# A change to a kernel

A Trainium2 kernel in Tile for eight cores. Each change is traced through the code before it is run; then its result is given, and at the end why.

## The kernel

This version passes the check below.

~~~python
from concourse import mybir
import concourse.bass as bass
BF = mybir.dt.bfloat16
F32 = mybir.dt.float32
I32 = mybir.dt.int32
ALU = mybir.AluOpType
AF = mybir.ActivationFunctionType
ET = mybir.EngineType
AX = mybir.AxisListType.X
EPS = 1e-5
ALL = [list(range(8))]
LNEXP = "natural_log_exp_and_others"
GELU = "gelu_and_others"
def input_shard_spec():
    r = ("core_a", "core_b", "hbm")
    return {
        "x": (r, None, None, None),
        "L0_ffn_Wg": (r, None, None),
        "L0_ffn_Wu": (r, None, None),
        "L0_ffn_Wd": (r, None, None),
    }
def kernel(tc, ins, outs):
    nc = tc.nc
    with tc.sbuf_pool(name="sb", bufs=1) as sb, tc.psum_pool(name="ps", bufs=1) as ps:
        with tc.manual_schedule(engines={ET.PE, ET.Activation, ET.DVE}):
            body(tc, nc, sb, ps, ins, outs)
def body(tc, nc, sb, ps, ins, outs):
    V, A, G, T = nc.vector, nc.scalar, nc.gpsimd, nc.tensor
    def ap(n):
        h = ins[n]
        return h[tuple(slice(None) for _ in h.shape)]
    def t(shape, dt, name):
        return sb.tile(shape, dt, name=name)
    cnt = [0]
    cur = []
    def open_m(name, bufs):
        cm = tc.psum_pool(name=name, bufs=1)
        cur[:] = [cm, cm.__enter__(), bufs]
    def close_m():
        cur[0].__exit__(None, None, None)
    def pm(name):
        cnt[0] += 1
        return cur[1].tile([128, 512], F32, name=f"{name}{cnt[0]}", tag="m", bufs=cur[2])
    open_m("ma", 5)
    def ptw():
        cnt[0] += 1
        return ps.tile([128, 1024], BF, name=f"tw{cnt[0]}", tag="tw", bufs=1)
    def pw():
        cnt[0] += 1
        return ps.tile([128, 1024], BF, name=f"w{cnt[0]}", tag="w", bufs=2)
    def mm(out, lhsT, rhs, start, stop):
        return T.matmul(out, lhsT=lhsT, rhs=rhs, start=start, stop=stop, skip_group_check=True)
    def act(out, in_, func, **kw):
        return A.activation(out=out, in_=in_, func=func, **kw)
    A.preload_act_table_set(LNEXP)
    wz = t([128, 512], BF, "wz")
    V.memset(wz[:], 0.0)
    def warm(n, tag="tw"):
        cnt[0] += 1
        d = ps.tile([128, 512], F32, name=f"warm{cnt[0]}", tag=tag, bufs=1 if tag == "tw" else 2)
        for _ in range(n):
            mm(d[:], wz[:, 0:128], wz[:], True, True)
    def keep(z, n):
        for _ in range(n):
            mm(z[:], wz[:, 0:128], wz[:], False, False)
    idt = t([128, 128], BF, "idt")
    G.memset(idt[:], 0.0)
    G.affine_select(out=idt[:], in_=idt[:], pattern=[[-1, 128]], compare_op=ALU.not_equal, fill=1.0, base=0, channel_multiplier=1)
    Pm = t([39, 148], BF, "Pm")
    G.memset(Pm[:], 0.0)
    G.affine_select(out=Pm[:, 0:144], in_=Pm[:, 0:144], pattern=[[0, 4], [-1, 36]], compare_op=ALU.not_equal, fill=1.0, base=-1, channel_multiplier=1)
    G.affine_select(out=Pm[:, 0:144], in_=Pm[:, 0:144], pattern=[[0, 144]], compare_op=ALU.not_equal, fill=1.0, base=-37, channel_multiplier=1)
    G.affine_select(out=Pm[:, 144:148], in_=Pm[:, 144:148], pattern=[[0, 4]], compare_op=ALU.not_equal, fill=1.0, base=0, channel_multiplier=1)
    G.affine_select(out=Pm[:, 144:148], in_=Pm[:, 144:148], pattern=[[0, 4]], compare_op=ALU.not_equal, fill=1.0, base=-38, channel_multiplier=1)
    ones1 = t([1, 160], BF, "ones1")
    V.memset(ones1[:], 1.0)
    epst = t([128, 2], F32, "epst")
    V.memset(epst[:, 0:1], EPS)
    V.memset(epst[:, 1:2], EPS * EPS)
    def nat(name):
        return sb.tile([128, 4096], BF, name=name, tag=name[:3], bufs=1)
    xr = t([72, 16, 96], BF, "xr")
    nc.sync.dma_start(out=xr[:].rearrange("k p w -> k (p w)"), in_=ap("x").rearrange("b c (g p) w -> (b c g) (p w)", g=6))
    Wn = t([128, 2, 768], BF, "Wn")
    nc.sync.dma_start(out=Wn[:], in_=ap("L0_tok_W").rearrange("(h d) k -> d h k", h=2))
    ld = lambda out, in_: nc.sync.dma_start(out=out, in_=in_)
    posb = t([39, 256], BF, "posb")
    ld(posb[0:37, :], ap("L0_tok_pos_embedding")[0])
    ld(posb[37:38, :], ap("L0_tok_b").unsqueeze(0))
    ld(posb[38:39, :], ap("L0_tok_class_token")[0])
    qkvn = t([128, 3, 2, 256], BF, "qkvn")
    bqkv = t([1, 768], BF, "bqkv")
    for i, n in enumerate("qkv"):
        ld(qkvn[:, i], ap(f"L0_attn_{n}_w").rearrange("(h d) k -> d h k", h=2))
    for i, n in enumerate("qkv"):
        ld(bqkv[0:1, i * 256:i * 256 + 256], ap(f"L0_attn_{n}_b").unsqueeze(0))
    lnv = t([8, 128], BF, "lnv")
    for i, n in enumerate(["ln1_w", "ln1_b", "ln2_w", "ln2_b"]):
        ld(lnv[2 * i:2 * i + 2, :], ap("L0_attn_" + n).rearrange("(h d) -> h d", h=2))
    on = t([128, 2, 256], BF, "on")
    ld(on[:], ap("L0_attn_o_w").rearrange("(h d) k -> d h k", h=2))
    fcn = sb.tile([128, 8, 256], BF, name="fcn", tag="fcn", bufs=1)
    ld(fcn[:], ap("L0_attn_fc_w").rearrange("(c d) k -> d c k", d=128))
    pjn = sb.tile([128, 2, 1024], BF, name="pjn", tag="pjn", bufs=1)
    ld(pjn[:], ap("L0_attn_proj_w").rearrange("(h d) k -> d h k", h=2))
    ob = t([1, 256], BF, "ob")
    ld(ob[:], ap("L0_attn_o_b").unsqueeze(0))
    fcb = t([1, 1024], BF, "fcb")
    ld(fcb[:], ap("L0_attn_fc_b").unsqueeze(0))
    pjb = t([1, 256], BF, "pjb")
    ld(pjb[:], ap("L0_attn_proj_b").unsqueeze(0))
    gan = t([16, 256], BF, "gan")
    ld(gan[:], ap("L0_ffn_gate_w"))
    Wgt, Wut = nat("Wgn"), nat("Wun")
    Wgn = Wgt[:].rearrange("p (e c k) -> p e c k", e=2, c=8)
    Wun = Wut[:].rearrange("p (e c k) -> p e c k", e=2, c=8)
    Wdn = t([128, 2, 2, 1024], BF, "Wdn")
    Sgn = t([128, 4, 256], BF, "Sgn")
    Sun = t([128, 4, 256], BF, "Sun")
    Sdn = t([128, 2, 512], BF, "Sdn")
    for e in range(2):
        nc.sync.dma_start(out=Wgn[:, e], in_=ap("L0_ffn_Wg")[e].rearrange("(c d) k -> d c k", d=128))
        nc.sync.dma_start(out=Wun[:, e], in_=ap("L0_ffn_Wu")[e].rearrange("(c d) k -> d c k", d=128))
    nc.sync.dma_start(out=Sgn[:], in_=ap("L0_ffn_Sg").rearrange("(c d) k -> d c k", d=128))
    nc.sync.dma_start(out=Sun[:], in_=ap("L0_ffn_Su").rearrange("(c d) k -> d c k", d=128))
    nc.sync.dma_start(out=Sdn[:], in_=ap("L0_ffn_Sd").rearrange("(h d) k -> d h k", h=2))
    for e in range(2):
        nc.sync.dma_start(out=Wdn[:, e], in_=ap("L0_ffn_Wd")[e].rearrange("(h d) k -> d h k", h=2))
    units = []
    def evac(i, out, in_):
        if i % 2 == 0:
            V.tensor_copy(out=out, in_=in_)
        else:
            A.copy(out=out, in_=in_)
    def queue(dst, blocks):
        for k in range(0, len(blocks), 4):
            units.append((dst, k * 128, blocks[k:k + 4]))
    def pmb():
        cnt[0] += 1
        return cur[1].tile([128, 1024], BF, name=f"mw{cnt[0]}", tag="m", bufs=cur[2])
    def bg_pe(n=2, pool=pw):
        pt = pool()
        todo = [units.pop(0) for _ in range(n)]
        for j, src in enumerate(b for u in todo for b in u[2]):
            T.transpose(pt[:, j * 128:j * 128 + 128], src, idt[:])
        return pt, todo
    def bg_ev(eng, work):
        pt, todo = work
        assert all(u[0] is todo[0][0] for u in todo)
        k, n = todo[0][1], 512 * len(todo)
        evac(eng, todo[0][0][:, k:k + n], pt[:, 0:n])
    def bg(eng, n=2):
        bg_ev(eng, bg_pe(n))
    woT = t([128, 2, 256], BF, "woT")
    fcT = t([128, 8, 2, 128], BF, "fcT")
    pjT = t([128, 8, 256], BF, "pjT")
    WgT = t([128, 2, 8, 2, 128], BF, "WgT")
    WuT = t([128, 2, 8, 2, 128], BF, "WuT")
    WdT = t([128, 2, 8, 256], BF, "WdT")
    SgT = t([128, 4, 2, 128], BF, "SgT")
    SuT = t([128, 4, 2, 128], BF, "SuT")
    SdT = t([128, 4, 256], BF, "SdT")
    queue(fcT[:].rearrange("p c k n -> p (c k n)"), [fcn[:, c, kh * 128:kh * 128 + 128] for c in range(8) for kh in range(2)])
    queue(woT[:].rearrange("p k n -> p (k n)"), [on[:, dh, kh * 128:kh * 128 + 128] for kh in range(2) for dh in range(2)])
    queue(pjT[:].rearrange("p c d -> p (c d)"), [pjn[:, dh, c * 128:c * 128 + 128] for c in range(8) for dh in range(2)])
    for e in range(2):
        for dst, src in ((WgT, Wgn), (WuT, Wun)):
            queue(dst[:, e].rearrange("p c k n -> p (c k n)"), [src[:, e, c, kh * 128:kh * 128 + 128] for c in range(8) for kh in range(2)])
    queue(SgT[:].rearrange("p c k n -> p (c k n)"), [Sgn[:, c, kh * 128:kh * 128 + 128] for c in range(4) for kh in range(2)])
    queue(SuT[:].rearrange("p c k n -> p (c k n)"), [Sun[:, c, kh * 128:kh * 128 + 128] for c in range(4) for kh in range(2)])
    queue(SdT[:].rearrange("p c d -> p (c d)"), [Sdn[:, dh, c * 128:c * 128 + 128] for c in range(4) for dh in range(2)])
    for e in range(2):
        queue(WdT[:, e].rearrange("p c d -> p (c d)"), [Wdn[:, e, dh, c * 128:c * 128 + 128] for c in range(8) for dh in range(2)])
    warm(6)
    xo = t([72, 6, 16, 16], BF, "xo")
    xrv = xr[:].rearrange("k p (g q) -> k g p q", g=6)
    V.tensor_copy(out=xo[:, :, 0:8], in_=xrv[:, :, 0:8])
    A.copy(out=xo[:, 2:6, 8:16], in_=xrv[:, 2:6, 8:16])
    V.tensor_copy(out=xo[:, 0:2, 8:16], in_=xrv[:, 0:2, 8:16])
    xs = t([128, 2, 3, 148], BF, "xs")
    WT = t([128, 6, 256], BF, "WT")
    for ph in range(2):
        pt = pw()
        for g in range(6):
            T.transpose(pt[:, g * 72:g * 72 + 72], xo[:, g, 8 * ph:8 * ph + 8].rearrange("k p q -> k (p q)"), idt[0:72, 0:72])
        for c in range(3):
            evac(ph + c, xs[:, ph, c, 0:144].rearrange("p (b h g) -> p b h g", b=4, h=6),
                 pt[:, 0:432].rearrange("p (g b c h) -> p c b h g", g=6, b=4, c=3)[:, c])
    for i in range(3):
        pt = cur[1].tile([128, 1024], BF, name=f"wt{i}", tag="m", bufs=5)
        for j in range(2):
            for h in range(2):
                T.transpose(pt[:, j * 256 + h * 128:j * 256 + h * 128 + 128], Wn[:, h, (2 * i + j) * 128:(2 * i + j) * 128 + 128], idt[:])
        evac(i, WT[:, 2 * i:2 * i + 2].rearrange("p k d -> p (k d)"), pt[:, 0:512])
    wt4 = cur[1].tile([128, 1024], BF, name="wt4", tag="m", bufs=5)
    h0p = [pm("h0")[0:74, 0:256] for _ in range(2)]
    for g in range(2):
        mm(h0p[g], Pm[:, g * 74:g * 74 + 74], posb[:], True, False)
        n = 74 if g == 0 else 70
        for k in range(6):
            mm(h0p[g][0:n], xs[:, k % 2, k // 2, g * 74:g * 74 + n], WT[:, k], False, k == 5)
    wqkv = t([128, 2, 768], BF, "wqkv")
    wtl = []
    for i in range(3):
        pt = pw() if i < 2 else wt4
        wtl.append(pt)
        for kh in range(2):
            for dh in range(2):
                T.transpose(pt[:, kh * 256 + dh * 128:kh * 256 + dh * 128 + 128], qkvn[:, i, dh, kh * 128:kh * 128 + 128], idt[:])
    zA, zB = pm("zA"), pm("zB")
    pt = ptw()
    T.transpose(pt[:, 0:8], lnv[:], idt[0:8, 0:8])
    mm(zA[:], ones1[:, 0:128], bqkv[:, 0:512], True, False)
    for j in range(4):
        mm(zB[32 * j:32 * j + 32, :], ones1[:, 128:160], bqkv[:, 256:768], True, False)
    def stats(src, name):
        st = t([74, 2, 6], F32, name + "st")
        mv = t([74, 2, 2], F32, name + "mv")
        return st, mv
    def stat(src, st, mv, g):
        V.bn_stats(out=st[:, g], in_=src[g] if isinstance(src, list) else src[:, g])
        V.bn_aggr(out=mv[:, g], in_=st[:, g])
    lt = t([74, 2], F32, "lt")
    def rstd(mv, r, g, scale=1.0, bias=0):
        act(lt[:, g:g + 1], mv[:, g, 1:2], AF.Ln, scale=scale, bias=epst[0:74, bias:bias + 1])
        return act(r[:, g:g + 1], lt[:, g:g + 1], AF.Exp, scale=-0.5)
    def add_ln(x, a, b, st, mv, r):
        for g in range(2):
            V.tensor_tensor(out=x[:, g], in0=a[:, g], in1=b[g], op=ALU.add)
        for g in range(2):
            V.bn_stats(out=st[:, g], in_=x[:, g])
        for g in range(2):
            V.bn_aggr(out=mv[:, g], in_=st[:, g])
        act(lt[:], mv[:, :, 1], AF.Ln, scale=1.0, bias=epst[0:74, 0:1])
        act(r[:], lt[:], AF.Exp, scale=-0.5)
    st1, mv1 = stats(h0p, "l1")
    r1, r1x = t([74, 2], F32, "r1"), t([74, 2], F32, "r1x")
    xn = t([74, 2, 256], BF, "xn")
    h0 = t([74, 2, 256], F32, "h0")
    x1 = t([74, 2, 256], F32, "x1")
    for g in range(2):
        stat(h0p, st1, mv1, g)
        rstd(mv1, r1, g, 1.0 + EPS, 1)
    lnT = t([128, 8], F32, "lnT")
    V.tensor_copy(out=lnT[:], in_=pt[:, 0:8])
    def wq(i, eng):
        evac(eng, wqkv[:, :, i * 256:i * 256 + 256], wtl[i][:, 0:512].rearrange("p (k d) -> p k d", k=2))
    for g in range(2):
        V.tensor_scalar(out=xn[:, g], in0=h0p[g], scalar1=mv1[:, g, 0:1], scalar2=r1[:, g:g + 1], op0=ALU.subtract, op1=ALU.mult)
    wq(2, 1)
    wq(0, 1)
    wq(1, 1)
    keep(zA, 2)
    def featmajor(src, dst, wi, vonly=False):
        pt = ptw()
        for g in range(2):
            for kh in range(2):
                T.transpose(pt[:, kh * 148 + g * 74:kh * 148 + g * 74 + 74], src[:, g, kh * 128:kh * 128 + 128], idt[0:74, 0:74])
        for kh in range(2):
            s = pt[:, kh * 148:kh * 148 + 148]
            d = dst[:, kh, 0:148]
            if wi is None:
                if kh == 0:
                    V.tensor_copy(out=dst[:, :, 0:148], in_=pt[:, 0:296].rearrange("p (k n) -> p k n", k=2))
            elif kh == 0 or vonly:
                V.tensor_scalar(out=d, in0=s, scalar1=lnT[:, wi + kh:wi + kh + 1], scalar2=lnT[:, wi + 2 + kh:wi + 3 + kh], op0=ALU.mult, op1=ALU.add)
            else:
                act(d, s, AF.Identity, scale=lnT[:, wi + 1:wi + 2], bias=lnT[:, wi + 3:wi + 4])
    xnT = t([128, 2, 160], BF, "xnT")
    G.memset(xnT[:, :, 148:160], 0.0)
    featmajor(xn, xnT, 0, True)
    zV = pm("zV")
    mm(zV[:, 0:256], ones1[:, 0:128], bqkv[:, 512:768], True, False)
    for j in range(4):
        mm(zV[32 * j:32 * j + 32, 256:320], ones1[:, 128:160], bqkv[:, 64 * j:64 * j + 64], False, False)
    bg(0)
    for kh in range(2):
        mm(zA[:], xnT[:, kh, 0:128], wqkv[:, kh, 0:512], False, kh == 1)
    for kh in range(2):
        for j in range(4):
            mm(zB[32 * j:32 * j + 32, :], xnT[:, kh, 128:160], wqkv[:, kh, 256:768], False, kh == 1)
    for kh in range(2):
        mm(zV[:, 0:256], xnT[:, kh, 0:128], wqkv[:, kh, 512:768], False, kh == 1)
    for kh in range(2):
        for j in range(4):
            mm(zV[32 * j:32 * j + 32, 256:320], xnT[:, kh, 128:160], wqkv[:, kh, 64 * j:64 * j + 64], False, kh == 1)
    def phi_exp(z, n, name):
        e = t([128, n], BF, name + "e")
        act(e[:], z, AF.Exp)
        return e
    def phi_min(e):
        V.tensor_scalar(out=e[:], in0=e[:], scalar1=1.0, scalar2=None, op0=ALU.min)
    def phi(z, e, n, name):
        r = t([128, n], BF, name)
        V.scalar_tensor_tensor(out=r[:], in0=z, scalar=1.0, in1=e[:], op0=ALU.add, op1=ALU.max)
        return r
    vA = t([128, 17, 16], BF, "vA")
    vB = t([128, 17, 16], BF, "vB")
    G.memset(vA[:, 16, :], 1.0)
    G.memset(vB[:, 16, :], 1.0)
    eA = phi_exp(zA[:], 512, "qkA")
    ekB = phi_exp(zB[:, 0:256], 256, "kB")
    eqB = phi_exp(zV[:, 256:320], 64, "qB")
    A.copy(out=vA[:, 0:16, :], in_=zV[:, 0:256].rearrange("p (h e) -> p e h", h=16))
    A.copy(out=vB[:, 0:16, :], in_=zB[:, 256:512].rearrange("p (h e) -> p e h", h=16))
    bg(1)
    for g in range(2):
        A.copy(out=h0[:, g], in_=h0p[g])
    w1 = bg_pe(1)
    w2 = bg_pe(2, ptw)
    phi_min(eA)
    phi_min(ekB)
    qkA = phi(zA[:], eA, 512, "qkA")
    phi_min(eqB)
    jobs = [(qkA[:, 64 * c:64 * c + 64], qkA[:, 256:512], vA, V) for c in range(4)]
    prs, p2s, Sbs = {}, {}, {}
    def prod1(n):
        q, k, v, E = jobs[n]
        pr = sb.tile([128, 4, 16, 16], BF, name=f"pr{n}", tag="pr", bufs=5)
        E.tensor_tensor(out=pr[:], in0=q.rearrange("p (h d) -> p h d", h=4).unsqueeze(2).to_broadcast([128, 4, 16, 16]),
                        in1=k.rearrange("p (h d) -> p h d", h=16).unsqueeze(1).to_broadcast([128, 4, 16, 16]), op=ALU.mult)
        prs[n] = pr
    def sum1(n, S):
        for d in range(16):
            mm(S, idt[:], prs[n][:].rearrange("p h g d -> p (h g) d")[:, :, d], d == 0, d == 15)
        Sb = t([128, 4, 16], BF, f"Sb{n}")
        A.copy(out=Sb[:].rearrange("p h g -> p (h g)"), in_=S)
        Sbs[n] = Sb
    def prod2(n):
        q, k, v, E = jobs[n]
        p2 = sb.tile([128, 4, 17, 16], BF, name=f"p2{n}", tag="p2", bufs=5)
        E.tensor_tensor(out=p2[:], in0=Sbs[n][:].unsqueeze(2).to_broadcast([128, 4, 17, 16]),
                        in1=v[:].unsqueeze(1).to_broadcast([128, 4, 17, 16]), op=ALU.mult)
        p2s[n] = p2
    atA = t([128, 256], BF, "atA")
    atB = t([128, 64], BF, "atB")
    NDs = []
    def sum2(n):
        ND = pm("ND")
        NDs.append(ND)
        for d in range(16):
            mm(ND[:, 0:68], idt[:], p2s[n][:].rearrange("p h e g -> p (h e) g")[:, :, d], d == 0, d == 15)
    def norm(n):
        ndv = NDs[n][:, 0:68].rearrange("p (h e) -> p h e", e=17)
        rc = t([128, 4], F32, f"rc{n}")
        V.reciprocal(out=rc[:], in_=ndv[:, :, 16])
        at = atA[:, 64 * n:64 * n + 64] if n < 4 else atB[:]
        V.tensor_tensor(out=at.rearrange("p (h e) -> p h e", e=16), in0=ndv[:, :, 0:16], in1=rc[:].unsqueeze(2).to_broadcast([128, 4, 16]), op=ALU.mult)
    prod1(0)
    kB = phi(zB[:, 0:256], ekB, 256, "kB")
    qB = phi(zV[:, 256:320], eqB, 64, "qB")
    jobs.append((qB[:], kB[:], vB, G))
    prod1(4)
    sum1(0, pm("S")[:, 0:64])
    bg_ev(1, w1)
    w3 = bg_pe()
    prod1(1)
    prod1(2)
    sum1(1, pm("S")[:, 0:64])
    bg_ev(1, w3)
    prod2(0)
    prod1(3)
    sum1(2, pm("S")[:, 0:64])
    w3 = bg_pe()
    prod2(1)
    sum1(4, pm("S")[:, 0:64])
    prod2(4)
    sum1(3, pm("S")[:, 0:64])
    for g in range(2):
        rstd(mv1, r1x, g)
    for g in range(2):
        G.tensor_scalar(out=x1[:, g], in0=h0[:, g], scalar1=mv1[:, g, 0:1], scalar2=r1x[:, g:g + 1], op0=ALU.subtract, op1=ALU.mult)
    bg_ev(1, w2)
    prod2(2)
    prod2(3)
    bg_ev(0, w3)
    sum2(0)
    w4 = bg_pe()
    norm(0)
    sum2(1)
    bg_ev(1, w4)
    norm(1)
    w5 = bg_pe()
    sum2(2)
    bg_ev(0, w5)
    norm(2)
    sum2(3)
    norm(3)
    op = [pm("op")[0:74, 0:256] for _ in range(2)]
    sum2(4)
    norm(4)
    aT = t([128, 2, 148], BF, "aT")
    pt = ptw()
    for kh in range(2):
        T.transpose(pt[:, kh * 128:kh * 128 + 128], atA[:, kh * 128:kh * 128 + 128], idt[:])
    mm(op[0], ones1[:, 0:74], ob[:], True, False)
    V.tensor_copy(out=aT[:, :, 0:128], in_=pt[:, 0:256].rearrange("p (k n) -> p k n", k=2))
    ptb = pw()
    T.transpose(ptb[0:64, 0:128], atB[:], idt[:])
    T.transpose(ptb[64:128, 0:128], atB[:], idt[:])
    mm(op[1], ones1[:, 0:74], ob[:], True, False)
    for kh in range(2):
        mm(op[0], aT[:, kh, 0:74], woT[:, kh], False, kh == 1)
    bv = ptb[:, 0:128].rearrange("p (a b n) -> p a b n", a=2, b=2)
    V.tensor_copy(out=aT[0:64, :, 128:148], in_=bv[0:64, :, 0, 0:20])
    V.tensor_copy(out=aT[64:128, :, 128:148], in_=bv[64:128, :, 1, 0:20])
    x2 = t([74, 2, 256], F32, "x2")
    st2, mv2 = stats(x2, "l2")
    r2 = t([74, 2], F32, "r2")
    xn2 = t([74, 2, 256], BF, "xn2")
    for kh in range(2):
        mm(op[1], aT[:, kh, 74:148], woT[:, kh], False, kh == 1)
    works = [bg_pe(), bg_pe()]
    warm(1)
    z = [pm("z") for _ in range(3)]
    zg_ = ((0, 3), (3, 6), (6, 8))
    gaT = t([128, 2, 16], BF, "gaT")
    pt = ptw()
    for kh in range(2):
        T.transpose(pt[:, kh * 16:kh * 16 + 16], gan[:, kh * 128:kh * 128 + 128], idt[0:16, 0:16])
    for i, (c0, c1) in enumerate(zg_):
        for c in range(c0, c1):
            mm(z[i][:, (c - c0) * 148:(c - c0) * 148 + 148], fcb[:, c * 128:c * 128 + 128], ones1[:, 0:148], c == c0, False)
    add_ln(x2, x1, op, st2, mv2, r2)
    V.tensor_copy(out=gaT[:].rearrange("p k e -> p (k e)"), in_=pt[:, 0:32])
    A.preload_act_table_set(GELU)
    bg_ev(1, works[0])
    for g in range(2):
        V.tensor_scalar(out=xn2[:, g], in0=x2[:, g], scalar1=mv2[:, g, 0:1], scalar2=r2[:, g:g + 1], op0=ALU.subtract, op1=ALU.mult)
    hx = t([74, 2, 256], F32, "hx")
    G.tensor_tensor(out=hx[:], in0=h0[:], in1=x2[:], op=ALU.add)
    warm(3)
    xn2T = t([128, 2, 148], BF, "xn2T")
    featmajor(xn2, xn2T, 4, True)
    bg_ev(0, works[1])
    gT = t([128, 8, 148], BF, "gT")
    sel = t([4, 128], BF, "sel")
    G.memset(sel[:], 0.0)
    for b in (0, -2):
        G.affine_select(out=sel[:], in_=sel[:], pattern=[[-1, 2], [0, 64]], compare_op=ALU.not_equal, fill=1.0, base=b, channel_multiplier=1)
    blk = t([128, 128], BF, "blk")
    G.memset(blk[:], 0.0)
    G.memset(blk[0:64, 0:64], 1.0)
    G.memset(blk[64:128, 64:128], 1.0)
    ji = t([128, 1], I32, "ji")
    G.iota(ji[0:64], pattern=[[0, 1]], base=0, channel_multiplier=1)
    G.iota(ji[64:128], pattern=[[0, 1]], base=0, channel_multiplier=1)
    jf = t([128, 1], F32, "jf")
    V.tensor_copy(out=jf[:], in_=ji[:])
    th0 = t([128, 1], F32, "th0")
    de = t([128, 1], F32, "de")
    ti = t([128, 1], I32, "ti")
    V.tensor_scalar(out=ti[:], in0=ji[:], scalar1=24, scalar2=1 << 23, op0=ALU.logical_shift_left, op1=ALU.bitwise_or)
    V.tensor_scalar(out=th0[:], in0=ti[:].bitcast(F32), scalar1=1.0, scalar2=None, op0=ALU.mult)
    nz = t([128, 1], F32, "nz")
    V.tensor_scalar(out=nz[:], in0=jf[:], scalar1=0.5, scalar2=None, op0=ALU.is_gt)
    V.tensor_tensor(out=th0[:], in0=th0[:], in1=nz[:], op=ALU.mult)
    n1 = t([128, 1], F32, "n1")
    V.tensor_scalar(out=n1[:], in0=jf[:], scalar1=1.5, scalar2=-0.25, op0=ALU.is_gt, op1=ALU.mult)
    V.tensor_scalar(out=n1[:], in0=n1[:], scalar1=1.0, scalar2=None, op0=ALU.add)
    V.tensor_tensor(out=de[:], in0=th0[:], in1=n1[:], op=ALU.mult)
    dB = t([128, 4, 128], BF, "dB")
    V.tensor_scalar(out=dB[:, 0], in0=blk[:], scalar1=de[:], scalar2=None, op0=ALU.mult)
    W2 = t([128, 4, 2], BF, "W2")
    for i in range(1, 4):
        V.tensor_scalar(out=dB[:, i], in0=blk[:], scalar1=3.0 / 64 ** i, scalar2=None, op0=ALU.mult)
    for i in range(4):
        V.tensor_copy(out=W2[:, i], in_=dB[:, i, 0:128:64])
    cj = t([128, 4], F32, "cj")
    base = 1.0
    cfin = 1.0 - sum(3.0 / 64 ** i for i in range(1, 4))
    for i in range(1, 4):
        V.tensor_scalar(out=cj[:, i:i + 1], in0=jf[:], scalar1=3.0 / 64 ** i, scalar2=1.0 - sum(3.0 / 64 ** q for q in range(1, i)), op0=ALU.mult, op1=ALU.add)
    id4 = idt[0:4, 0:4]
    onesb = t([128, 128], BF, "onesb")
    G.memset(onesb[:], 1.0)
    tri = t([128, 128], BF, "tri")
    G.memset(tri[:], 1.0)
    G.affine_select(out=tri[:], in_=tri[:], pattern=[[1, 128]], compare_op=ALU.is_ge, fill=0.0, base=0, channel_multiplier=-1)
    ioi = t([128, 148], I32, "ioi")
    G.iota(ioi[:], pattern=[[1, 148]], base=1, channel_multiplier=0)
    iob = t([128, 148], BF, "iob")
    G.tensor_copy(out=iob[:], in_=ioi[:])
    selc = t([18, 9, 2, 64], BF, "selc")
    G.memset(selc[:], 0.0)
    G.affine_select(out=selc[:].rearrange("p c e j -> p (c e) j"), in_=selc[:].rearrange("p c e j -> p (c e) j"), pattern=[[-1, 18], [0, 64]], compare_op=ALU.not_equal, fill=1.0, base=0, channel_multiplier=1)
    selq = t([4, 2, 64], BF, "selq")
    G.memset(selq[:], 0.0)
    for b in (0, -2):
        G.affine_select(out=selq[:, :, 21], in_=selq[:, :, 21], pattern=[[-1, 2]], compare_op=ALU.not_equal, fill=1.0, base=b, channel_multiplier=1)
    is1 = t([128, 1], F32, "is1")
    G.memset(is1[0:64], 0.0)
    G.memset(is1[64:128], 1.0)
    jp = t([128, 3], F32, "jp")
    for q in range(3):
        V.tensor_scalar(out=jp[:, q:q + 1], in0=jf[:], scalar1=float(64 * q + 1), scalar2=None, op0=ALU.add)
    for i, (c0, c1) in enumerate(zg_):
        for c in range(c0, c1):
            o = z[i][:, (c - c0) * 148:(c - c0) * 148 + 148]
            for kh in range(2):
                mm(o, fcT[:, c, kh], xn2T[:, kh], False, kh == 1)
        act(gT[:, c0:c1].rearrange("p c n -> p (c n)"), z[i][:, 0:(c1 - c0) * 148], AF.Gelu)
    A.preload_act_table_set(LNEXP)
    pp = [pm("pp")[0:74, 0:256] for _ in range(2)]
    for g in range(2):
        mm(pp[g], ones1[:, 0:74], pjb[:], True, False)
    for cs in ((0, 1, 2), (3, 4, 5), (6, 7)):
        for g in range(2):
            for c in cs:
                mm(pp[g], gT[:, c, g * 74:g * 74 + 74], pjT[:, c], False, c == 7)
    works = [bg_pe(), bg_pe(), bg_pe(2, pmb)]
    h1 = t([74, 2, 256], F32, "h1")
    h1b = t([74, 2, 256], BF, "h1b")
    st3, mv3 = stats(h1, "l3")
    r3 = t([74, 2], F32, "r3")
    hn = t([74, 2, 256], BF, "hn")
    warm(1)
    add_ln(h1, hx, pp, st3, mv3, r3)
    for w_ in works[:2]:
        bg_ev(1, w_)
    wk3 = works[2]
    G.tensor_copy(out=h1b[:], in_=h1[:])
    for g in range(2):
        V.tensor_scalar(out=hn[:, g], in0=h1[:, g], scalar1=mv3[:, g, 0:1], scalar2=r3[:, g:g + 1], op0=ALU.subtract, op1=ALU.mult)
    hna = t([128, 9, 256], BF, "hna")
    with tc.collective(replica_groups=ALL, shared_outs=[hna[:]], sems=1) as cc:
        (s,) = cc.sems
        k = cc.remote_dma_broadcast_einops(hna[0:74, 0:8, :], hn[:, 0, :], remote_sem=s, repeat="R p f -> S p R f")
        k = cc.remote_dma_broadcast_einops(hna[74:128, 0:8, :], hn[0:54, 1, :], remote_sem=s, repeat="R p f -> S p R f")
        k = cc.remote_dma_broadcast_einops(hna[:, 8, :], hn[54:70, 1, :], remote_sem=s, repeat="R p f -> S (R p) f")
        cc.wait_inc(s, 48, acquire=[hna[:]])
    hnT = t([128, 2, 148], BF, "hnT")
    featmajor(hn, hnT, None, True)
    work = bg_pe()
    lg = pm("lg")[0:74, 0:32].rearrange("p (g e) -> p g e", g=2)
    for g in range(2):
        for kh in range(2):
            mm(lg[:, g], hnT[:, kh, g * 74:g * 74 + 74], gaT[:, kh], kh == 0, kh == 1)
    nmx = t([74, 2], F32, "nmx")
    V.tensor_reduce(out=nmx[:], in_=lg, axis=AX, op=ALU.max, negate=True)
    bg_ev(0, work)
    warm(4)
    ex = t([74, 2, 16], F32, "ex")
    sm = t([74, 2], F32, "sm")
    for g in range(2):
        act(ex[:, g], lg[:, g], AF.Exp, bias=nmx[:, g:g + 1], accum_out=sm[:, g:g + 1])
    bg_ev(1, wk3)
    V.reciprocal(out=sm[:], in_=sm[:])
    wt = t([74, 2, 8, 2, 2], BF, "wt")
    hi = wt[:, :, :, 0, :]
    lo_ = wt[:, :, :, 1, :]
    exv = ex[:].rearrange("p g (s e) -> p g s e", e=2)
    V.tensor_tensor(out=hi, in0=exv, in1=sm[:].unsqueeze(2).unsqueeze(3).to_broadcast([74, 2, 8, 2]), op=ALU.mult)
    for g in range(2):
        V.scalar_tensor_tensor(out=lo_[:, g], in0=exv[:, g], scalar=sm[:, g:g + 1], in1=hi[:, g], op0=ALU.mult, op1=ALU.subtract)
    bg(1)
    pt = ptw()
    for g in range(2):
        T.transpose(pt[0:32, g * 74:g * 74 + 74], wt[:, g].rearrange("p s t e -> p (s t e)"), idt[0:74, 0:74])
    wT = t([32, 148], BF, "wT")
    V.tensor_copy(out=wT[:], in_=pt[0:32, 0:148])
    key = t([4, 8, 148], BF, "key")
    with tc.collective(replica_groups=ALL, shared_outs=[key[:]], sems=1) as cc:
        (s,) = cc.sems
        cc.remote_dma_broadcast_einops(key[:], wT[:], remote_sem=s, rearrange="R (S q) n -> S q R n")
        cc.wait_inc(s, 16, acquire=[key[:]])
    bg(1)
    warm(2)
    close_m()
    open_m("mb", 1)
    La, Lb = (cur[1].tile([128, 1024], F32, name=n) for n in ("La", "Lb"))
    for i, l in enumerate((La, Lb)):
        mm(l[:, 0:512], sel[:], key[:, 4 * i:4 * i + 4, 0:128], True, True)
        mm(l[:, 512:592], sel[:], key[:, 4 * i:4 * i + 4, 128:148], True, True)
    klo = t([4, 8, 16], BF, "klo")
    G.tensor_copy(out=klo[:], in_=key[:, :, 128:144])
    kt = pm("kt")
    kv = kt[:, 0:36].rearrange("p (c q) -> p c q", q=4)
    ktb = t([128, 9, 4], BF, "ktb")
    ktf = t([128, 9, 2], F32, "ktf")
    KP = 148.0 - 592 / 2.0
    junk1 = t([128, 592], BF, "junk1")
    junk2 = t([128, 592], BF, "junk2")
    msk = t([128, 4], BF, "msk")
    lo = t([128, 1], F32, "lo")
    lo2 = t([128, 2], F32, "lo2")
    sp, sp2 = kt[:, 128:144], kt[:, 64:66]
    tcur = th0
    for it in range(4):
        cd = t([128, 1], F32, f"cd{it}")
        ca = t([128, 1], F32, f"ca{it}")
        V.tensor_scalar(out=junk1[:], in0=La[:, 0:592], scalar1=tcur[:], scalar2=KP, op0=ALU.is_ge, op1=ALU.subtract, accum_out=cd[:])
        if it == 0:
            for c in range(9):
                lhs = key[:, c, 0:128] if c < 8 else klo[:].rearrange("p r i -> p (r i)")
                mm(kv[:, c], lhs, id4, True, True)
        work = bg_pe()
        warm(2 if it in (1, 2) else 1)
        act(junk2[:], Lb[:, 0:592], AF.Sign, scale=-1.0, bias=tcur[:], accum_out=ca[:])
        if it == 0:
            A.copy(out=ktb[:], in_=kv)
            G.tensor_tensor(out=ktf[:], in0=ktb[:, :, 0:2], in1=ktb[:, :, 2:4], op=ALU.add)
        if it == 3:
            A.preload_act_table_set(GELU)
        bg_ev(1, work)
        if it == 3:
            warm(2)
        V.scalar_tensor_tensor(out=msk[:, it:it + 1], in0=ca[:], scalar=-0.5, in1=cd[:], op0=ALU.mult, op1=ALU.is_ge)
        tn = t([128, 1], F32, f"tn{it}")
        if it == 0:
            mm(sp[:, 0:1], dB[:, 0], msk[:, 0:1], True, True)
            mm(sp2, msk[:, 0:1].to_broadcast([128, 128]), W2[:, 0], True, True)
            V.tensor_copy(out=lo[:], in_=sp[:, 0:1])
            V.tensor_tensor(out=tn[:], in0=cj[:, 1:2], in1=lo[:], op=ALU.mult)
            V.tensor_copy(out=lo2[:], in_=sp2)
        elif it < 3:
            for i in range(1, it + 1):
                mm(sp[:, it:it + 1], dB[:, i], msk[:, i:i + 1], i == 1, i == it)
            V.tensor_scalar(out=tn[:], in0=sp[:, it:it + 1], scalar1=cj[:, it + 1:it + 2], scalar2=lo[:], op0=ALU.add, op1=ALU.mult)
        tcur = tn
    for i in range(1, 4):
        mm(sp[:, 10:12], msk[:, i:i + 1].to_broadcast([128, 128]), W2[:, i], i == 1, i == 3)
    warm(2)
    thr = t([128, 2], F32, "thr")
    V.scalar_tensor_tensor(out=thr[:], in0=sp[:, 10:12], scalar=cfin, in1=lo2[:], op0=ALU.add, op1=ALU.mult)
    mk = t([128, 10, 2], BF, "mk")
    G.memset(mk[:, 9], 0.0)
    V.tensor_tensor(out=mk[:, 0:9], in0=ktf[:], in1=thr[:].unsqueeze(1).to_broadcast([128, 9, 2]), op=ALU.is_ge)
    close_m()
    open_m("mc", 5)
    pin = pm("pin")
    pv = pin[:, 0:20].rearrange("p (c e) -> p c e", e=2)
    mm(pin[:, 0:20], tri[:], mk[:].rearrange("p c e -> p (c e)"), True, False)
    for s_ in range(1, 10):
        mm(pv[:, s_:10], onesb[:], mk[:, 0:10 - s_], False, s_ == 9)
    warm(2)
    pos = t([128, 18], BF, "pos")
    V.tensor_tensor(out=pos[:], in0=pin[:, 0:18], in1=mk[:, 0:9].rearrange("p c e -> p (c e)"), op=ALU.mult)
    posd = t([128, 18, 2], BF, "posd")
    V.tensor_copy(out=posd[:], in_=pos[:].unsqueeze(2).to_broadcast([128, 18, 2]))
    ncl = t([128, 2], F32, "ncl")
    pt = ptw()
    T.transpose(pt[0:18, 0:128], pos[:], idt[:])
    oh = nat("Wgn_oh")[:, 0:2664].rearrange("p (c j) -> p c j", c=18)
    def onehot(c0, c1):
        n = c1 - c0
        V.tensor_tensor(out=oh[:, c0:c1].rearrange("p c (a b) -> p c a b", b=2),
                        in0=iob[:].rearrange("p (a b) -> p a b", b=2).unsqueeze(1).to_broadcast([128, n, 74, 2]),
                        in1=posd[:, c0:c1].unsqueeze(2).to_broadcast([128, n, 74, 2]), op=ALU.is_equal)
    onehot(0, 4)
    posT = t([18, 128], BF, "posT")
    A.copy(out=posT[:], in_=pt[0:18, 0:128])
    A.copy(out=ncl[:], in_=pin[:, 18:20])
    for c0, c1 in ((4, 8), (8, 13), (13, 18)):
        onehot(c0, c1)
    ga = [pm("ga"), pm("ga")]
    def gather(kh, c):
        mm(ga[kh][:, 0:296], hna[:, c, kh * 128:kh * 128 + 128], oh[:, 2 * c:2 * c + 2].rearrange("p e j -> p (e j)"), c == 0, c == 8)
    for c0, c1 in ((0, 2), (2, 4), (4, 6), (6, 9)):
        for kh in range(2):
            for c in range(c0, c1):
                gather(kh, c)
    pra, prb, prc = [ps.tile([128, 512], F32, name="pr" + k, tag=g_, bufs=n_) for k, g_, n_ in (("a", "tw", 1), ("b", "w", 2), ("c", "w", 2))]
    posr = t([128, 1184], BF, "posr")
    def posrow(o, c0, c1):
        for c in range(c0, c1):
            mm(o[:, (c - c0) * 128:(c - c0) * 128 + 128], selc[:, c].rearrange("p e j -> p (e j)"), posT[:], True, True)
    nt = t([128, 1], F32, "nt")
    G.tensor_tensor(out=nt[:], in0=ncl[:, 1:2], in1=ncl[:, 0:1], op=ALU.subtract)
    G.tensor_tensor(out=nt[:], in0=nt[:], in1=is1[:], op=ALU.mult)
    G.tensor_tensor(out=nt[:], in0=nt[:], in1=ncl[:, 0:1], op=ALU.add)
    G.tensor_scalar(out=nt[:], in0=nt[:], scalar1=-1.0, scalar2=148.0, op0=ALU.mult, op1=ALU.add)
    ohT = nat("Wun_ohT")[:, 0:3552].rearrange("p (q n) -> p q n", q=3)
    xg = t([128, 2, 2, 150], BF, "xg")
    G.memset(xg[:, :, :, 148], 0.0)
    for e in range(2):
        G.tensor_copy(out=xg[:, :, e, 149], in_=hnT[:, :, 144])
    posrow(pra, 0, 4)
    V.tensor_copy(out=xg[:, 0, :, 0:148], in_=ga[0][:, 0:296].rearrange("p (e j) -> p e j", e=2))
    A.copy(out=xg[:, 1, :, 0:148], in_=ga[1][:, 0:296].rearrange("p (e j) -> p e j", e=2))
    hT = t([128, 2, 8, 192], BF, "hT")
    def side_pe(i):
        if i == 0:
            posrow(prb, 4, 8)
            posrow(prc, 8, 9)
        if i == 1:
            for e in range(2):
                for c in range(9):
                    mm(wsp[:, 2 * e:2 * e + 2], oh[:, 2 * c + e, 0:128], ktb[:, c, e:4:2], c == 0 and e == 0, c == 8)
    def side_ev(i):
        if i == 0:
            A.copy(out=posr[:, 0:512], in_=pra[:])
            V.tensor_copy(out=posr[:, 1024:1152], in_=prc[:, 0:128])
            V.tensor_scalar(out=posr[:, 1152:1184], in0=iob[:, 0:32], scalar1=nt[:], scalar2=150.0, op0=ALU.is_le, op1=ALU.mult)
        if i == 1:
            A.copy(out=posr[:, 512:1024], in_=prb[:])
        if 2 <= i < 5:
            V.tensor_scalar(out=ohT[:, i - 2], in0=posr[:], scalar1=jp[:, i - 2:i - 1], scalar2=None, op0=ALU.is_equal)
    G.memset(hT[:, :, :, 150:192], 0.0)
    for e in range(2):
        for c0, c1 in ((0, 3), (3, 6), (6, 8)):
            n = (c1 - c0) * 150
            zg, zu = pm("zg"), pm("zu")
            for z, w in ((zg, WgT), (zu, WuT)):
                for c in range(c0, c1):
                    for kh in range(2):
                        mm(z[:, (c - c0) * 150:(c - c0) * 150 + 150], w[:, e, c, kh], xg[:, kh, e], kh == 0, kh == 1)
            i = e * 3 + c0 // 3
            if i == 1:
                wsp = ps.tile([128, 512], F32, name="wsp", tag="tw", bufs=1)
            side_pe(i)
            gl = sb.tile([128, 450], BF, name=f"gl{e}{c0}", tag="gl", bufs=3)
            act(gl[:, 0:n], zg[:, 0:n], AF.Gelu)
            V.tensor_tensor(out=hT[:, e, c0:c1, 0:150], in0=gl[:, 0:n].rearrange("p (c n) -> p c n", n=150), in1=zu[:, 0:n].rearrange("p (c n) -> p c n", n=150), op=ALU.mult)
            side_ev(i)
    for e in range(2):
        mm(wsp[64 * e:64 * e + 64, 4:5], selq[:, e], key[:, 0, 144:145], False, False)
        mm(wsp[64 * e:64 * e + 64, 5:6], onesb[0:1, 0:64], idt[0:1, 1:2], False, False)
        for c in range(9):
            mm(wsp[64 * e:64 * e + 20, 4:6], oh[:, 2 * c + e, 128:148], ktb[:, c, e:4:2], False, c == 8)
    ws = t([128, 6], F32, "ws")
    V.tensor_copy(out=ws[:], in_=wsp[:, 0:6])
    wsel = t([128, 3], F32, "wsel")
    for e in range(2):
        for q in range(2):
            V.tensor_tensor(out=wsel[64 * e:64 * e + 64, q:q + 1], in0=ws[64 * q:64 * q + 64, 2 * e:2 * e + 1], in1=ws[64 * q:64 * q + 64, 2 * e + 1:2 * e + 2], op=ALU.add)
    V.tensor_tensor(out=wsel[:, 2:3], in0=ws[:, 4:5], in1=ws[:, 5:6], op=ALU.add)
    eo = t([128, 3, 256], BF, "eo")
    for q, (j0, m) in enumerate(((0, 64), (64, 64), (128, 64))):
        eop = pm("eop")
        for c in range(8):
            for e in range(2):
                mm(eop[64 * e:64 * e + m, 0:256], hT[:, e, c, j0:j0 + m], WdT[:, e, c], c == 0, c == 7)
        V.tensor_scalar(out=eo[:, q], in0=eop[:, 0:256], scalar1=wsel[:, q:q + 1], scalar2=None, op0=ALU.mult)
    hsT = t([128, 4, 148], BF, "hsT")
    def shared(c0):
        zg, zu = pm("sg"), pm("su")
        for z, w in ((zg, SgT), (zu, SuT)):
            for c in range(c0, c0 + 2):
                for kh in range(2):
                    mm(z[:, (c - c0) * 148:(c - c0) * 148 + 148], w[:, c, kh], hnT[:, kh], kh == 0, kh == 1)
        gs = sb.tile([128, 450], BF, name=f"gs{c0}", tag="gl", bufs=3)
        act(gs[:, 0:296], zg[:, 0:296], AF.Gelu)
        V.tensor_tensor(out=hsT[:, c0:c0 + 2].rearrange("p c n -> p (c n)"), in0=gs[:, 0:296], in1=zu[:, 0:296], op=ALU.mult)
    shared(0)
    part = t([128, 2, 8, 128], BF, "part")
    partB = t([128, 256], BF, "partB")
    partC = t([32, 256], BF, "partC")
    for h in range(2):
        for c in (0, 4):
            sc = pm("sc")
            for b in range(4):
                for q in range(3):
                    mm(sc[:, b * 128:b * 128 + 128], ohT[:, q, (c + b) * 128:(c + b) * 128 + 128], eo[:, q, 128 * h:128 * h + 128], q == 0, q == 2)
            evac(c // 4, part[:, h, c:c + 4].rearrange("p c d -> p (c d)"), sc[:])
    sc = pm("sc")
    for q in range(3):
        mm(sc[:, 0:256], ohT[:, q, 1024:1152], eo[:, q], q == 0, q == 2)
    mm(sc[0:32, 256:512], ohT[:, 2, 1152:1184], eo[:, 2], True, True)
    V.tensor_copy(out=partB[:], in_=sc[:, 0:256])
    A.copy(out=partC[:], in_=sc[0:32, 256:512])
    shared(2)
    RA = [t([128, 8, 128], BF, f"RA{h}") for h in range(2)]
    RB = t([128, 256], BF, "RB")
    RC = t([32, 256], BF, "RC")
    OH = [sb.tile([128, 8, 256], BF, name=f"OA{h}", tag=("fcn", "pjn")[h], bufs=1) for h in range(2)]
    OB = t([20, 8, 256], BF, "OB")
    with tc.collective(replica_groups=ALL, shared_outs=[RA[0][:], RA[1][:], RB[:], RC[:], OH[0][:], OH[1][:], OB[:]], sems=6) as cc:
        s, s3, s2, *so = cc.sems
        cc.remote_dma_broadcast_einops(RA[0][:], part[:, 0], remote_sem=s, rearrange="R p S f -> S p R f")
        cc.remote_dma_broadcast_einops(RA[1][:], part[:, 1], remote_sem=s3, rearrange="R p S f -> S p R f")
        cc.remote_dma_broadcast_einops(RB[:], partB[:], remote_sem=s2, rearrange="R (S p) f -> S (R p) f")
        cc.remote_dma_broadcast_einops(RC[:], partC[:], remote_sem=s2, rearrange="R (S p) f -> S (R p) f")
        cc.wait_inc(s, 16, acquire=[RA[0][:]])
        cc.wait_inc(s3, 16, acquire=[RA[1][:]])
        cc.wait_inc(s2, 32, acquire=[RB[:], RC[:]])
        assert not units, len(units)
        sBw = t([128, 8, 20], BF, "sBw")
        sCw = t([32, 8, 20], BF, "sCw")
        G.memset(sBw[:], 0.0)
        G.memset(sCw[:], 0.0)
        G.affine_select(out=sBw[:], in_=sBw[:], pattern=[[-16, 8], [-1, 20]], compare_op=ALU.not_equal, fill=1.0, base=0, channel_multiplier=1)
        G.affine_select(out=sCw[:], in_=sCw[:], pattern=[[-4, 8], [-1, 20]], compare_op=ALU.not_equal, fill=1.0, base=16, channel_multiplier=1)
        G.memset(sBw[:, :, 16:20], 0.0)
        G.memset(sCw[:, :, 0:16], 0.0)
        sB = t([128, 20], BF, "sB")
        sC = t([32, 20], BF, "sC")
        for dst, src in ((sB, sBw), (sC, sCw)):
            G.tensor_tensor(out=src[:, 0:4], in0=src[:, 0:4], in1=src[:, 4:8], op=ALU.add)
            G.tensor_tensor(out=src[:, 0:2], in0=src[:, 0:2], in1=src[:, 2:4], op=ALU.add)
            G.tensor_tensor(out=dst[:], in0=src[:, 0], in1=src[:, 1], op=ALU.add)
        shf = t([74, 128], BF, "shf")
        G.memset(shf[:], 0.0)
        G.affine_select(out=shf[:], in_=shf[:], pattern=[[-1, 128]], compare_op=ALU.not_equal, fill=1.0, base=74, channel_multiplier=1)
        fpA = [pm(f"fpA{h}")[:, 0:128] for h in range(2)]
        fpB = pm("fpB")[0:20, 0:256]
        def base(h):
            d = slice(128 * h, 128 * h + 128)
            mm(fpA[h], idt[0:74, :], h1b[:, 0, d], True, False)
            mm(fpA[h], shf[:], h1b[:, 1, d], False, False)
            for c in range(2):
                mm(fpA[h], hsT[:, c, 0:128], SdT[:, c, d], False, False)
        FA = [t([128, 128], BF, f"FA{h}") for h in range(2)]
        FB = t([20, 256], BF, "FB")
        base(0)
        for h in range(2):
            for r in range(8):
                mm(fpA[h], idt[:], RA[h][:, r], False, False)
            for c in range(2, 4):
                mm(fpA[h], hsT[:, c, 0:128], SdT[:, c, 128 * h:128 * h + 128], False, c == 3)
            evac(h, FA[h][:], fpA[h])
            if h == 0:
                base(1)
        mm(fpB, idt[0:74, 54:74], h1b[:, 1], True, False)
        for c in range(4):
            mm(fpB, hsT[:, c, 128:148], SdT[:, c], False, False)
        mm(fpB, sB[:], RB[:], False, False)
        mm(fpB, sC[:], RC[:], False, True)
        V.tensor_copy(out=FB[:], in_=fpB)
        for h in range(2):
            for k in range(2):
                cc.remote_dma_broadcast_einops(OH[k][64 * k:64 * k + 64, :, 128 * h:128 * h + 128], FA[h][64 * k:64 * k + 64], remote_sem=so[k], repeat="R p f -> S p R f")
        cc.remote_dma_broadcast_einops(OB[:], FB[:], remote_sem=so[2], repeat="R p f -> S p R f")
        cc.wait_inc(so[0], 32, acquire=[OH[0][:]])
        cc.wait_inc(so[1], 32, acquire=[OH[1][:]])
        cc.wait_inc(so[2], 16, acquire=[OB[:]])
    o = outs[0][:, :, :].rearrange("(r b) n d -> b n r d", b=4)
    nc.sync.dma_start(out=o[0, 1:37], in_=OH[0][0:36])
    A.dma_start(out=o[1, 1:29], in_=OH[0][36:64])
    nc.sync.dma_start(out=o[1, 29:37], in_=OH[1][64:72])
    A.dma_start(out=o[2, 1:37], in_=OH[1][72:108])
    nc.sync.dma_start(out=o[3, 1:21], in_=OH[1][108:128])
    A.dma_start(out=o[3, 21:37], in_=OB[0:16])
    nc.sync.dma_start(out=o[:, 0], in_=OB[16:20])
    close_m()
~~~

## The check

Each version is built for the chip and then run in the instruction-level simulator with its race detector on. The run must end, and the outputs must be finite and agree with the reference within bounds. A version can fail by a data race, a semaphore race, a deadlock, NaN or inf, wrong values, a read of memory that it has not written, or a refusal by the build. The simulator fills memory that was never written with NaN and refuses most reads of bytes that still belong to an earlier tile. Tile gives a tile its slot at its first write; tiles of one tag take their slots in the order in which the code first writes them, while other ready work may be reordered; a deadlock over slots is found when the kernel is built.

## Change 1, to the kernel above

~~~diff
--- before.py
+++ after.py
@@ -481,13 +481,14 @@
     G.iota(ioi[:], pattern=[[1, 148]], base=1, channel_multiplier=0)
     iob = t([128, 148], BF, "iob")
     G.tensor_copy(out=iob[:], in_=ioi[:])
-    selc = t([18, 9, 2, 64], BF, "selc")
-    G.memset(selc[:], 0.0)
-    G.affine_select(out=selc[:].rearrange("p c e j -> p (c e) j"), in_=selc[:].rearrange("p c e j -> p (c e) j"), pattern=[[-1, 18], [0, 64]], compare_op=ALU.not_equal, fill=1.0, base=0, channel_multiplier=1)
     selq = t([4, 2, 64], BF, "selq")
     G.memset(selq[:], 0.0)
     for b in (0, -2):
         G.affine_select(out=selq[:, :, 21], in_=selq[:, :, 21], pattern=[[-1, 2]], compare_op=ALU.not_equal, fill=1.0, base=b, channel_multiplier=1)
+    m20 = t([128, 1], F32, "m20")
+    G.memset(m20[:], 0.0)
+    G.memset(m20[0:20], 1.0)
+    G.memset(m20[64:84], 1.0)
     is1 = t([128, 1], F32, "is1")
     G.memset(is1[0:64], 0.0)
     G.memset(is1[64:128], 1.0)
@@ -640,8 +641,9 @@
     V.tensor_copy(out=posd[:], in_=pos[:].unsqueeze(2).to_broadcast([128, 18, 2]))
     ncl = t([128, 2], F32, "ncl")
     pt = ptw()
-    T.transpose(pt[0:18, 0:128], pos[:], idt[:])
-    oh = nat("Wgn_oh")[:, 0:2664].rearrange("p (c j) -> p c j", c=18)
+    T.transpose(pt[0:18, 0:128], pos[:].rearrange("p (c e) -> p e c", e=2), idt[:])
+    ohn = nat("Wgn_oh")
+    oh = ohn[:, 0:2664].rearrange("p (c j) -> p c j", c=18)
     def onehot(c0, c1):
         n = c1 - c0
         V.tensor_tensor(out=oh[:, c0:c1].rearrange("p c (a b) -> p c a b", b=2),
@@ -660,11 +662,11 @@
         for kh in range(2):
             for c in range(c0, c1):
                 gather(kh, c)
-    pra, prb, prc = [ps.tile([128, 512], F32, name="pr" + k, tag=g_, bufs=n_) for k, g_, n_ in (("a", "tw", 1), ("b", "w", 2), ("c", "w", 2))]
     posr = t([128, 1184], BF, "posr")
-    def posrow(o, c0, c1):
-        for c in range(c0, c1):
-            mm(o[:, (c - c0) * 128:(c - c0) * 128 + 128], selc[:, c].rearrange("p e j -> p (e j)"), posT[:], True, True)
+    pdr = tc.dram_tile([18, 128], BF, name="pdr")
+    nc.sync.dma_start(out=pdr[:], in_=posT[:])
+    for e in range(2):
+        (nc.sync, nc.scalar)[e].dma_start(out=posr[64 * e:64 * e + 64, 0:1152], in_=pdr[9 * e:9 * e + 9].rearrange("c n -> (c n)").unsqueeze(0).to_broadcast([64, 1152]))
     nt = t([128, 1], F32, "nt")
     G.tensor_tensor(out=nt[:], in0=ncl[:, 1:2], in1=ncl[:, 0:1], op=ALU.subtract)
     G.tensor_tensor(out=nt[:], in0=nt[:], in1=is1[:], op=ALU.mult)
@@ -675,25 +677,16 @@
     G.memset(xg[:, :, :, 148], 0.0)
     for e in range(2):
         G.tensor_copy(out=xg[:, :, e, 149], in_=hnT[:, :, 144])
-    posrow(pra, 0, 4)
+    wsp = ps.tile([128, 512], F32, name="wsp", tag="tw", bufs=1)
+    for e in range(2):
+        for c in range(9):
+            mm(wsp[:, 2 * e:2 * e + 2], oh[:, 2 * c + e, 0:128], ktb[:, c, e:4:2], c == 0 and e == 0, c == 8)
     V.tensor_copy(out=xg[:, 0, :, 0:148], in_=ga[0][:, 0:296].rearrange("p (e j) -> p e j", e=2))
     A.copy(out=xg[:, 1, :, 0:148], in_=ga[1][:, 0:296].rearrange("p (e j) -> p e j", e=2))
     hT = t([128, 2, 8, 192], BF, "hT")
-    def side_pe(i):
-        if i == 0:
-            posrow(prb, 4, 8)
-            posrow(prc, 8, 9)
+    def side_ev(i):
         if i == 1:
-            for e in range(2):
-                for c in range(9):
-                    mm(wsp[:, 2 * e:2 * e + 2], oh[:, 2 * c + e, 0:128], ktb[:, c, e:4:2], c == 0 and e == 0, c == 8)
-    def side_ev(i):
-        if i == 0:
-            A.copy(out=posr[:, 0:512], in_=pra[:])
-            V.tensor_copy(out=posr[:, 1024:1152], in_=prc[:, 0:128])
             V.tensor_scalar(out=posr[:, 1152:1184], in0=iob[:, 0:32], scalar1=nt[:], scalar2=150.0, op0=ALU.is_le, op1=ALU.mult)
-        if i == 1:
-            A.copy(out=posr[:, 512:1024], in_=prb[:])
         if 2 <= i < 5:
             V.tensor_scalar(out=ohT[:, i - 2], in0=posr[:], scalar1=jp[:, i - 2:i - 1], scalar2=None, op0=ALU.is_equal)
     G.memset(hT[:, :, :, 150:192], 0.0)
@@ -706,25 +699,26 @@
                     for kh in range(2):
                         mm(z[:, (c - c0) * 150:(c - c0) * 150 + 150], w[:, e, c, kh], xg[:, kh, e], kh == 0, kh == 1)
             i = e * 3 + c0 // 3
-            if i == 1:
-                wsp = ps.tile([128, 512], F32, name="wsp", tag="tw", bufs=1)
-            side_pe(i)
             gl = sb.tile([128, 450], BF, name=f"gl{e}{c0}", tag="gl", bufs=3)
             act(gl[:, 0:n], zg[:, 0:n], AF.Gelu)
             V.tensor_tensor(out=hT[:, e, c0:c1, 0:150], in0=gl[:, 0:n].rearrange("p (c n) -> p c n", n=150), in1=zu[:, 0:n].rearrange("p (c n) -> p c n", n=150), op=ALU.mult)
             side_ev(i)
-    for e in range(2):
-        mm(wsp[64 * e:64 * e + 64, 4:5], selq[:, e], key[:, 0, 144:145], False, False)
-        mm(wsp[64 * e:64 * e + 64, 5:6], onesb[0:1, 0:64], idt[0:1, 1:2], False, False)
-        for c in range(9):
-            mm(wsp[64 * e:64 * e + 20, 4:6], oh[:, 2 * c + e, 128:148], ktb[:, c, e:4:2], False, c == 8)
-    ws = t([128, 6], F32, "ws")
-    V.tensor_copy(out=ws[:], in_=wsp[:, 0:6])
+    for c in range(9):
+        x_ = 2 * c * 148 + 128
+        mm(wsp[:, 4:8], ohn[:, x_:x_ + 296].rearrange("p (e j) -> p e j", e=2)[:, :, 0:64], ktb[:, c], False, c == 8)
+    mm(wsp[:, 8:9], selq[:].rearrange("p e j -> p (e j)"), key[:, 0, 144:145], False, True)
+    ws = t([128, 9], F32, "ws")
+    V.tensor_copy(out=ws[:], in_=wsp[:, 0:9])
     wsel = t([128, 3], F32, "wsel")
-    for e in range(2):
+    wt2 = t([128, 1], F32, "wt2")
+    for e in range(2):
+        h_ = slice(64 * e, 64 * e + 64)
         for q in range(2):
-            V.tensor_tensor(out=wsel[64 * e:64 * e + 64, q:q + 1], in0=ws[64 * q:64 * q + 64, 2 * e:2 * e + 1], in1=ws[64 * q:64 * q + 64, 2 * e + 1:2 * e + 2], op=ALU.add)
-    V.tensor_tensor(out=wsel[:, 2:3], in0=ws[:, 4:5], in1=ws[:, 5:6], op=ALU.add)
+            V.tensor_tensor(out=wsel[h_, q:q + 1], in0=ws[64 * q:64 * q + 64, 2 * e:2 * e + 1], in1=ws[64 * q:64 * q + 64, 2 * e + 1:2 * e + 2], op=ALU.add)
+    for e in range(2):
+        h_ = slice(64 * e, 64 * e + 64)
+        V.tensor_tensor(out=wt2[h_], in0=ws[h_, 4 + e:5 + e], in1=ws[h_, 6 + e:7 + e], op=ALU.add)
+    V.scalar_tensor_tensor(out=wsel[:, 2:3], in0=wt2[:], scalar=m20[:], in1=ws[:, 8:9], op0=ALU.mult, op1=ALU.add)
     eo = t([128, 3, 256], BF, "eo")
     for q, (j0, m) in enumerate(((0, 64), (64, 64), (128, 64))):
         eop = pm("eop")
~~~

### Trace

**Step 1. Hunks in order.**
- Hunk 1 drops `selc` (18 partitions, 2304 bytes each) and adds `m20` [128,1] F32, filled by three `G.memset` calls.
- Hunk 2 feeds the `pos` transpose as `"p (c e) -> p e c"`. It names the whole [128,4096] tile `ohn` (tag `Wgn`), with `oh` as its columns 0:2664.
- Hunk 3 drops `pra, prb, prc` and `posrow`. It adds the DRAM tile `pdr` [18,128], one write DMA and two broadcast DMAs into `posr`.
- Hunk 4 moves `wsp` (tag `tw`) and its 18 matmuls ahead of the `xg` copies, and trims `side_ev`.
- Hunk 5 replaces the tail matmuls with nine into `wsp[:, 4:8]` and one into `wsp[:, 8:9]`. `ws` grows to nine columns, `wt2` is added, and `wsel[:, 2:3]` comes from a `scalar_tensor_tensor`.

**Step 2. Hunk 1, `m20`.** Every partition is written by `G.memset(m20[:], 0.0)`, then 0:20 and 64:84 become 1. The three writes overlap on one engine. The Trainium skill's GPSIMD page says each core serves its own 16 partitions, so overlapping bytes are rewritten by the same core, and Tile tracks the WAW besides. The only users of `selc` were in `posrow`, which is gone too. SBUF use falls.

**Step 3. Hunk 2, row order of `posT`.** Is the new order what the DMAs expect? `pos` column is 2c+e. The view makes row 9e+c, so e=0,c=0 is row 0, e=0,c=8 is row 8, e=1,c=0 is row 9 and e=1,c=8 is row 17. `pdr[9 * e:9 * e + 9]` then holds expert e, c=0..8, 128 values each, 1152 in all. The old `selc` put row 2c+e on partitions 64e..64e+63 at columns 128c, so the contents agree. The stationary free dims are 2 by 9, steps 1 and 2, which is 18 columns for `pt[0:18, 0:128]`. Whether the builder insists on a two-dimensional operand is not shown.

**Step 4. Hunk 3, the DRAM round trip.** `posT` is fully written by `A.copy(out=posT[:], in_=pt[0:18, 0:128])` before the first DMA. The two reads of `pdr` depend on its write. Tile generates that semaphore wait, so queue order is not relied on. The Activation queue would stall at its DMA until `pdr` lands; that write needs only the earlier `posT` copy, so there is no cycle. The destinations are partition halves 0:64 and 64:128, columns 0:1152. Columns 1152:1184 come from `side_ev(1)`, and the first full read of `posr` is `side_ev(2)`. All bytes are written by then. `nc.scalar` and `nc.sync` DMAs involve no cast.

**Step 5. Hunk 4, `wsp` slot and bits.** Tag `tw` has one slot. Its previous user is `pt` with the `pos` transpose, whose only reader is the `posT` copy, already issued on Activation. No later `tw` allocation precedes the read of `wsp`. The first matmul, c=0 e=0, has start true: it clears the bits of the bank. The c=0 e=1 matmul into columns 2:4 finds clear bits and overwrites. `oh` blocks 0..17 are written by the four `onehot` calls, and the columns read, 0:128 of each block, are inside them.

**Step 6. Hunk 5, accumulation columns.** `wsp[:, 4:8]` is first touched with start false on clear bits: c=0 overwrites and c=1..8 add. Column 8 is written once by the `selq` matmul. `ws` copies 0:9, all of which are produced. The rhs `ktb[:, c]` is hi0, hi1, lo0, lo1, so `ws[h_, 4 + e]` plus `ws[h_, 6 + e]` is the hi and lo pair of expert e. The `tensor_tensor` inputs start in one quadrant in each call.

**Step 7. Hunk 5, the stationary window.** Which bytes of `ohn` does each trip read? `x_ = 2 * c * 148 + 128`, then 296 columns viewed as (2,148), keeping `[:, :, 0:64]`.
- c=0: x_=128. e=0 reads 128:192, which is columns 128:148 of block 0 and the first 44 of block 1. e=1 reads 276:340, running into block 2. All are written.
- c=4: x_=1312. Reads 1312:1376 and 1460:1524, all below 2664.
- c=8: x_=2496. e=0 reads 2496:2560. e=1 reads 2644:2708.

`oh` ends at column 2664. Block 17 starts at 2516, so its columns 128:148 are 2644:2664. The remaining 44 columns, 2664:2708, lie beyond everything `onehot` writes. The slice itself, 2496:2792, fits the 4096-wide tile, so no bounds check objects.

**Step 8. Does anything write 2664:2708?** `ohn` is named only in its allocation, in the definition of `oh`, and in this matmul. No memset covers it. `nat` gives it tag `Wgn` with one slot, whose previous owner is the weight tile `Wgt`. `Wgn` was loaded whole: `Wgn[:, e]` for two experts fills 4096 columns. Physically those bytes hold old gate weights, finite but belonging to the earlier tile. The simulator refuses such a read.

**Step 9. Does the mask save it?** The stray columns land on partitions 84:128 of `wsp[:, 4:8]`, and `m20` is zero there. With old finite weights the product would be zero, so the values would survive on silicon. The mask acts after the matmul has read the bytes, however, so it does not remove the read.

**Step 10. Weighing.** The read of `ohn` columns 2664:2708 at c=8 occurs on every schedule. Ordering, PSUM bits and the DRAM trip close. Build acceptance of three-dimensional stationary operands and of `tc.dram_tile` stays unshown and is the lesser risk. The forecast is a refused read of bytes that still hold another tile's data, at the ninth tail matmul.

Verdict before the run: it reads memory that it has not written, or goes out of bounds (chance of passing: 8 in 100).

### Result

The version was refused by the build.

~~~text
AssertionError: matmul: the stationary operand (lhsT) lowers to [[18, 128], [1, 2], [2, 9]], which must be a [K, M] pattern with exactly one free dimension (got 3 dims including the partition dim); slice or rearrange lhsT so its free dims merge (the compiler back end: "RHS AP can only have one free dimension")
~~~

## Trying a fix

The message refuses a stationary operand with two free dims. Its pattern, 128 partitions at step 18, then [1, 2] and [2, 9], is `pos[:].rearrange("p (c e) -> p e c", e=2)` in hunk 2's transpose: row 18, e at step 1, c at step 2. Steps 1 and 2 in that order cannot merge, which step 3 left open. The same slip stands in the tail matmul: `ohn` viewed as (2, 148) and cut to 64 gives steps 148 and 1, which cannot merge either. That view at c=8 also reads 2644:2708, past the 2664 columns written. A repair can supply both orders contiguously: a small copy of `pos` in e, c order keeps the DMAs as written, and a zeroed tile with 64 columns per block keeps nine tail matmuls and removes the stray read.

~~~diff
--- before.py
+++ after.py
@@ -486,4 +486,6 @@
     for b in (0, -2):
         G.affine_select(out=selq[:, :, 21], in_=selq[:, :, 21], pattern=[[-1, 2]], compare_op=ALU.not_equal, fill=1.0, base=b, channel_multiplier=1)
+    oht = t([128, 18, 64], BF, "oht")
+    G.memset(oht[:], 0.0)
     m20 = t([128, 1], F32, "m20")
     G.memset(m20[:], 0.0)
@@ -638,11 +640,12 @@
     pos = t([128, 18], BF, "pos")
     V.tensor_tensor(out=pos[:], in0=pin[:, 0:18], in1=mk[:, 0:9].rearrange("p c e -> p (c e)"), op=ALU.mult)
+    pose = t([128, 2, 9], BF, "pose")
+    V.tensor_copy(out=pose[:], in_=pos[:].rearrange("p (c e) -> p e c", e=2))
     posd = t([128, 18, 2], BF, "posd")
     V.tensor_copy(out=posd[:], in_=pos[:].unsqueeze(2).to_broadcast([128, 18, 2]))
     ncl = t([128, 2], F32, "ncl")
     pt = ptw()
-    T.transpose(pt[0:18, 0:128], pos[:].rearrange("p (c e) -> p e c", e=2), idt[:])
-    ohn = nat("Wgn_oh")
-    oh = ohn[:, 0:2664].rearrange("p (c j) -> p c j", c=18)
+    T.transpose(pt[0:18, 0:128], pose[:].rearrange("p e c -> p (e c)"), idt[:])
+    oh = nat("Wgn_oh")[:, 0:2664].rearrange("p (c j) -> p c j", c=18)
     def onehot(c0, c1):
         n = c1 - c0
@@ -704,7 +707,7 @@
             V.tensor_tensor(out=hT[:, e, c0:c1, 0:150], in0=gl[:, 0:n].rearrange("p (c n) -> p c n", n=150), in1=zu[:, 0:n].rearrange("p (c n) -> p c n", n=150), op=ALU.mult)
             side_ev(i)
+    V.tensor_copy(out=oht[:, :, 0:20], in_=oh[:, :, 128:148])
     for c in range(9):
-        x_ = 2 * c * 148 + 128
-        mm(wsp[:, 4:8], ohn[:, x_:x_ + 296].rearrange("p (e j) -> p e j", e=2)[:, :, 0:64], ktb[:, c], False, c == 8)
+        mm(wsp[:, 4:8], oht[:, 2 * c:2 * c + 2].rearrange("p e j -> p (e j)"), ktb[:, c], False, c == 8)
     mm(wsp[:, 8:9], selq[:].rearrange("p e j -> p (e j)"), key[:, 0, 144:145], False, True)
     ws = t([128, 9], F32, "ws")
~~~

Both operands now merge to one free dim, of 18 and 128 columns. `oht` is wholly zeroed, then columns 0:20 of each block come from written one-hot columns, so expert e lands on partitions 64e to 64e+19. It takes 2304 bytes per partition, what `selc` gave back; `pose` adds 36. The build stopped before `tc.dram_tile` and the broadcast DMAs, so a fault hidden there is the main risk; the slot and PSUM order stay as traced. Chance of passing: 80 in 100.

The patched version passed the check.

The run confirms that the build accepts both flattened operands, `tc.dram_tile` and the broadcast DMAs, and that the values agree; the patched version was not run on a chip. The patch cures the fault. No run tested the `oht` hunk alone: that the build would refuse the old tail view too follows from the rule in the message, and the stray read rests on the arithmetic of step 7. It gives up reading the one-hot tile in place, adding a memset and two Vector copies, and leaves `m20` redundant, since `oht` is already zero where the mask is.

## Why change 1 failed

The rule that decides the case comes from the message: lhsT has exactly one free dimension (the 3D operand of `perf_mode=DoubleRow` aside), so whatever view is passed must reduce to a single step and count. Before the change these lines were protected because the transpose took plain `pos[:]`, and the tail used `oh[:, 2 * c + e, 128:148]`, each with one free dim.

On a chip. The build refuses this version, so no program exists and nothing reaches a chip.

The trace in hindsight. Step 3 went wrong. It derived "2 by 9, steps 1 and 2" exactly, then left it with "Whether the builder insists on a two-dimensional operand is not shown", and step 10 ranked it a lesser risk. The merge arithmetic was not done. The printed code flattens multi-dimensional stationary operands before the call: `"k p q -> k (p q)"`, `"p s t e -> p (s t e)"`, `"p e j -> p (e j)"`. The moving operand `key[:, 4 * i:4 * i + 4, 0:128]` keeps two free dims that cannot merge (4 at step 148, 128 at step 1), which suggests that lhsT is the restricted side. Step 7 read the (2,148) view with 64 columns kept and never asked whether it was legal as lhsT. Step 2 also gave one false reason, though not one behind this failure: a Pool instruction counts its cores from its operand's start partition, so `m20[64:84]` is not rewritten by the cores that the full memset used there, and the tracked WAW is left to order the two.

Steps 7 and 8 are right that columns 2664:2708 of `ohn` were unwritten in the new tile. That read was not run, since the build stopped earlier. The patched version no longer makes it: its tail matmuls read `oht`, which `G.memset(oht[:], 0.0)` fills before columns 0:20 of each block are copied in.

To carry over. When a change permutes or windows the stationary operand of a matmul (without DoubleRow) or a transpose, write out its steps and counts and check that the free dims merge into one; a view that swaps the order of interleaved columns does not.
